# A change to a kernel

A Trainium2 kernel in raw Bass. Each change is traced through the code before it is run; then its result is given, and at the end why.

## The inputs

From the reference program:

~~~python
kernel_name = 'mk_flamingo_gated_d2_seqx_r4_f86d08'
~~~

The reference program's inputs, by name, type and shape:

~~~text
x: float32 [16, 100, 256]
ctx_768: float32 [16, 361, 192]
g_xattn: float32 [2]
g_ffn: float32 [2]
L0_xattn_Wq: float32 [256, 256]
L0_xattn_bq: float32 [256]
L0_xattn_Wk: float32 [192, 256]
L0_xattn_bk: float32 [256]
L0_xattn_Wv: float32 [192, 256]
L0_xattn_bv: float32 [256]
L0_xattn_W1: float32 [256, 512]
L0_xattn_b1: float32 [512]
L0_xattn_W2: float32 [512, 256]
L0_xattn_b2: float32 [256]
L0_ffn_Wq: float32 [256, 512]
L0_ffn_bq: float32 [512]
L0_ffn_bn_gamma: float32 [64]
L0_ffn_bn_beta: float32 [64]
L0_ffn_sub_key0: float32 [32, 32]
L0_ffn_sub_key1: float32 [32, 32]
L0_ffn_expert_down: float32 [256, 256]
L0_ffn_expert_up: float32 [256, 256]
L1_xattn_Wq: float32 [256, 512]
L1_xattn_Wk: float32 [192, 512]
L1_xattn_Wv: float32 [192, 512]
L1_xattn_Wo: float32 [512, 256]
L1_xattn_bo: float32 [256]
L1_ffn_w1: float32 [8, 256, 1024]
L1_ffn_w2: float32 [8, 1024, 256]
~~~

## The kernel

This version passes the check below. Parts that the changes do not touch are left out, as marked.

~~~python
from contextlib import ExitStack
import concourse.bass as bass
from concourse import mybir
F32 = mybir.dt.float32
BF16 = mybir.dt.bfloat16
F32R = mybir.dt.float32r
ALU = mybir.AluOpType
ACT = mybir.ActivationFunctionType
AX = mybir.AxisListType
B, S, D = 16, 100, 256
M, DC = 361, 192
DT = DC - 128
MP = M + 1
KEY0, VAL0, KEY1, VAL1 = (slice(0, 256), slice(256, 512), slice(512, 1024), slice(1024, 1536))
H0, D0 = 16, 16
H1, D1 = 8, 64
HID = 512
MSTART = [0, 128, M - 128]
OVERLAP = 2 * 128 - MSTART[2]
TOP, NKEY, NEXP = 4, 32, 256
# ... lines 21 to 23 left out
def program(nc, x, ctxT, g_xattn, g_ffn, Wq0, bq0, Wk0, bk0, Wv0, bv0, W1, b1, W2, b2, Wqf, bqf, gamma, beta,
            key0, key1, downT, up, Wq1, Wk1, Wv1, Wo1, bo1, w1T, w2, out):
    with ExitStack() as stack:
        def sb(name, shape, dt=F32):
            return stack.enter_context(nc.sbuf_tensor(name, shape, dt))
        def sem(name):
            return stack.enter_context(nc.semaphore(name))
        psum = stack.enter_context(nc.psum_tensor("psum", [128, 8, 512], F32))
        def bank(n, *dims, parts=128, dt=F32):
            size = 1
            for d in dims:
                size *= d
            ap = psum[0:parts, n, 0:size] if dt == F32 else psum[0:parts, n, :].bitcast(dt)[:, 0:size]
            if len(dims) == 1:
                return ap
            names = " ".join("abc"[:len(dims)])
            return ap.rearrange(f"p ({names}) -> p {names}", **{n: d for n, d in zip("abc", dims)})
        ups = sb("ups", [128, 2, D])
        wq1 = sb("wq1", [128, 2, HID])
        wctx = sb("wctx", [128, 4, 1536], F32R)
        wo1 = sb("wo1", [128, 4, D])
        bq0s = sb("bq0s", [128, 2]); bk0s = sb("bk0s", [128, 2]); bqfs = sb("bqfs", [128, 4])
        bv0b = sb("bv0b", [128, D]); bv0m = sb("bv0m", [128, D])
        b1b = sb("b1b", [S, HID]); b2b = sb("b2b", [S, D]); bo1b = sb("bo1b", [S, D])
        gb2 = sb("gb2", [S, D]); gbo = sb("gbo", [S, D])
        gate = sb("gate", [128, 4]); tgate = sb("tgate", [128, 4])
        gam = sb("gam", [128, 1]); bet = sb("bet", [128, 1])
        ident = sb("ident", [128, 128]); identb = sb("identb", [128, 128], BF16)
        negones = sb("negones", [96, 128], BF16)
# ... lines 53 to 57 left out
        lastmask = sb("lastmask", [128, 1])
        samedim = sb("samedim", [128, 128])
        half = sb("half", [128, 1])
        eps = sb("eps", [S, 1]); scratch = sb("scratch", [1, 1])
        xs = sb("xs", [S, B, D])
        hidden = sb("hidden", [S, B, NEXP])
        qall = sb("qall", [128, 4, B * S])
        qstat = sb("qstat", [128, 4, B, 6])
        prod = sb("prod", [128, 2, D])
        ctx = sb("ctx", [128, 2, MP])
        cparts = sb("cparts", [128, 4, MP], F32R)
        stat = sb("stat", [S, 2, 6]); mv = sb("mv", [S, 2, 2]); rstd = sb("rstd", [S, 2, 1]); vare = sb("vare", [S, 2, 1])
        xl = sb("xl", [S, 2, D]); xT = sb("xT", [128, 2, S]); xT2 = sb("xT2", [128, 2, S])
        mx = sb("mx", [S, H0]); parts = sb("parts", [S, 2, 96], BF16); mxb = sb("mxb", [96, 2, 8, S], BF16)
        prob = sb("prob", [128, 4, 3, 4, S])
        oTp = sb("oTp", [128, 4, S]); rden = sb("rden", [S, H0]); o = sb("o", [S, HID]); oT = sb("oT", [128, 4, S])
        early = stack.enter_context(ExitStack())
        def sb1(name, shape, dt=F32):
            return early.enter_context(nc.sbuf_tensor(name, shape, dt))
        wq0 = sb1("wq0", [128, 2, D])
        w1s = sb1("w1s", [128, 2, HID]); w2s = sb1("w2s", [128, 4, D]); wqf = sb1("wqf", [128, 2, HID])
        downs = sb1("downs", [128, 2, NEXP])
        e1 = sb1("e1", [128, 4, D]); e2 = sb1("e2", [128, 4, D])
        qT = sb1("qT", [128, 2, S]); qm = sb1("qm", [128, 2, 2, S])
        qhi = sb1("qhi", [128, 2, 2, S], F32R); qlo = sb1("qlo", [128, 2, 2, S], F32R)
        khi = sb1("khi", [128, 2, MP], F32R); klo = sb1("klo", [128, 2, MP], F32R)
        qstack = sb1("qstack", [96, 2, 4, 2, S], F32R); kstack = sb1("kstack", [96, 2, 4, MP], F32R)
        v0 = sb1("v0", [128, 3, H0, 32])
# ... lines 86 to 89 left out
        ring_full = [sem(f"ring_full{i}") for i in range(4)]
        ring_free = [sem(f"ring_free{i}") for i in range(4)]
        st_full = [sem(f"st_full{i}") for i in range(2)]
        st_free = [sem(f"st_free{i}") for i in range(2)]
        o_full = sem("o_full"); o_free = sem("o_free")
        tail_full = sem("tail_full"); tail_free = sem("tail_free")
        ln1_stat = sem("ln1_stat"); ln1_var = sem("ln1_var"); ln1_eps = sem("ln1_eps"); ln1_rstd = sem("ln1_rstd"); xl1_ready = sem("xl1_ready")
        ln2_stat = sem("ln2_stat"); ln2_var = sem("ln2_var"); ln2_eps = sem("ln2_eps"); ln2_rstd = sem("ln2_rstd"); xl2_ready = sem("xl2_ready")
        q_masked = sem("q_masked"); q_hi = sem("q_hi"); q_lo = sem("q_lo"); k_hi = sem("k_hi")
        qstack_loaded = sem("qstack_loaded"); kstack_loaded = sem("kstack_loaded"); padded = sem("padded")
        wparts_ready = sem("wparts_ready"); wstage_loaded = sem("wstage_loaded"); halves = sem("halves")
        ctx_hi = sem("ctx_hi"); ctx_lo = sem("ctx_lo"); ctx_mix = sem("ctx_mix")
        biased = sem("biased"); parts_hi = sem("parts_hi"); parts_ready = sem("parts_ready")
        rden_ready = sem("rden_ready"); qstat_done = sem("qstat_done"); mul_done = sem("mul_done")
# ... lines 104 to 117 stand in the diff
        chunk = [slice(m, m + 128) for m in MSTART]
        PASSES = [(0, 0), (0, 1), (1, 0), (2, 2), (3, 3)]
        def split_hi(act, n, loaded_sem, hi):
            act.wait_ge(loaded_sem, 48 * n + 48)
            nc.scalar.activation(cparts[:, 0, :], ctx[:, 0, :], ACT.Identity).then_inc(hi, 1)
            nc.scalar.activation(cparts[:, 3, :], ctx[:, 1, :], ACT.Identity).then_inc(hi, 1)
        def split_lo(pool, n, hi, lo):
            pool.wait_ge(hi, 2 * n + 2)
            nc.gpsimd.tensor_tensor(cparts[:, 1, :], ctx[:, 0, :], cparts[:, 0, :].bitcast(F32), ALU.subtract).then_inc(lo, 1)
        def split_mix(dve, n, hi, mix):
            dve.wait_ge(hi, 2 * n + 2)
            nc.vector.scalar_tensor_tensor(cparts[:, 2, :], cparts[:, 3, :].bitcast(F32), negupper[:], ctx[:, 1, :], ALU.mult,
                                           ALU.add).then_inc(mix, 1)
        def load_context(eng, b, done):
            eng.dma_start(ctx[:, 0, 0:M], ctxT[b, 0:128, :]).then_inc(done, 16)
            for i in range(2):
                eng.dma_start(ctx[64 * i:64 * i + 64, 1, 0:M], ctxT[b, 128:DC, :]).then_inc(done, 16)
        wstage = prob[:].rearrange("p g m h s -> p (g m h s)")[:, 0:2 * 1536].rearrange("p (k n) -> p k n", k=2)
        with nc.Block() as block:
            @block.sync
            def _(sp):
                sp.dma_start(xs[:], x.rearrange("b s d -> s b d")).then_inc(x_loaded, 16)
                def load_experts(b):
                    sp.dma_start(e1[:], w1T[b]).then_inc(e_loaded, 16)
                    sp.dma_start(e2[:], w2[b]).then_inc(e_loaded, 16)
# ... lines 143 to 156 left out
                load_experts(0)
# ... lines 158 to 161 left out
                sp.dma_start(bo1b[:], bo1.partition_broadcast(S)).then_inc(loaded, 16)
                for w, src in ((ups, up), (wq1, Wq1), (wo1, Wo1)):
                    sp.dma_start(w[:], src.rearrange("(k p) n -> p k n", p=128)).then_inc(late_loaded, 16)
# ... lines 165 to 193 stand in the diff
            def _(pool):
                for t in (ident, identb, samedim, parts, partmask):
                    nc.gpsimd.memset(t[:], 0.0).then_inc(zeroed, 1)
                for t in (quads, headmask1, ones4, lastmask, v0):
                    nc.gpsimd.memset(t[:], 1.0).then_inc(zeroed, 1)
                nc.gpsimd.memset(ctx[:, :, M:MP], 0.0).then_inc(padded, 1)
                nc.gpsimd.memset(negupper[:], -1.0).then_inc(zeroed, 1)
                nc.gpsimd.memset(negones[:], -1.0).then_inc(consts_ready, 1)
# ... lines 202 to 227 left out
                select(lastmask[:], [[0, 1]], -OVERLAP, ALU.is_ge, 0.0)
                select(v0[:, 2, :, :].rearrange("p h d -> p (h d)"), [[0, H0 * 32]], -OVERLAP, ALU.is_ge, 0.0)
                pool.wait_ge(loaded, NLOADED)
                pool.wait_ge(gates_ready, 1)
                nc.gpsimd.tensor_scalar(gb2[:], b2b[:], tgate[0:S, 0:1], None, ALU.mult).then_inc(consts_ready, 1)
# ... lines 233 to 253 stand in the diff
                        nc.gpsimd.tensor_tensor(vare[:, 1, :], mv[:, 1, 1:2], eps[:], ALU.add).then_inc(ln2_eps, 1)
# ... lines 255 to 262 stand in the diff
                step(B - 1, True, True, False)
                step(B, False, True, False)
            @block.scalar
            def _(act):
                act.wait_ge(loaded, NLOADED)
                nc.scalar.activation(tgate[:], gate[:], ACT.Tanh).then_inc(gates_ready, 1)
                act.wait_ge(wstage_loaded, 12 * 16)
                nc.scalar.activation(wctx[:, 0, :], wstage[:, 0, :], ACT.Identity).then_inc(wparts_ready, 1)
                nc.scalar.activation(wctx[:, 2, :], wstage[:, 1, :], ACT.Identity).then_inc(wparts_ready, 1)
                act.wait_ge(padded, 1)
# ... lines 273 to 309 stand in the diff
                step(B - 1, True, True, False)
                step(B, False, True, False)
            @block.vector
            def _(dve):
# ... lines 314 to 324 left out
                def norm(b, k, stat_sem, var_sem, rstd_sem, ready):
                    carry()
                    nc.vector.bn_stats(stat[:, k, :], xs[:, b, :]).then_inc(stat_sem, 1)
                    dve.wait_ge(stat_sem, b + 1)
                    carry()
                    nc.vector.bn_aggr(mv[:, k, :], stat[:, k, :]).then_inc(var_sem, 1)
                def norm_apply(b, k, rstd_sem, ready):
# ... lines 332 to 394 stand in the diff
                        nc.vector.reduce_max(mx[:, i:i + 1], bank(bk, M, parts=S), AX.X).then_inc(ring_free[bk], 1)
                    def split(c):
                        for i in range(4):
                            bk, n = ring(f"s{8 * c + 4 + i}", b)
                            dve.wait_ge(ring_free[bk], n + 1)
                        nc.vector.tensor_copy(parts[:, c, 0:8], mx[:, 8 * c:8 * c + 8]).then_inc(parts_hi, 1)
                        dve.wait_ge(parts_hi, 2 * b + c + 1)
                        nc.vector.tensor_tensor(parts[:, c, 32:40], mx[:, 8 * c:8 * c + 8], parts[:, c, 0:8],
                                                ALU.subtract).then_inc(parts_ready, 1)
                    def spread(c):
                        k, n = stb(f"m{c}", b)
                        dve.wait_ge(st_full[k], n + 1)
                        nc.vector.tensor_tensor(mxb[:, c, :, :],
# ... lines 408 to 439 stand in the diff
                step(B - 1, True, True, False)
                step(B, False, True, False)
            @block.tensor
            def _(pe):
                pe.wait_ge(loaded, NLOADED)
# ... lines 445 to 522 stand in the diff
                        for g in range(4):
# ... lines 524 to 576 stand in the diff
                            for k in range(2):
                                last = nc.tensor.matmul(bank(7, 4, S)[:, mo, :], wqf[:, k, 128 * mo:128 * mo + 128], xT2[:, k, :],
# ... lines 579 to 613 stand in the diff
        keys = sb("keys", [128, NKEY]); keysq = sb("keysq", [128, NKEY]); keyn = sb("keyn", [128, 1]); keyr = sb("keyr", [128, 1])
        keyd = sb("keyd", [128, 128]); keyT = sb("keyT", [128, 128])
        keys_loaded = sem("keys_loaded"); agg_ready = sem("agg_ready"); mean_summed = sem("mean_summed"); bn_step = sem("bn_step")
# ... lines 617 to 825 left out
                def norm(b, k, stat_sem, var_sem):
                    carry()
                    nc.vector.bn_stats(stat[:, k, :], xs[:, b, :]).then_inc(stat_sem, 1)
                    dve.wait_ge(stat_sem, b + 1)
                    carry()
                    nc.vector.bn_aggr(mv[:, k, :], stat[:, k, :]).then_inc(var_sem, 1)
                def norm_apply(b, k, rstd_sem, ready):
                    dve.wait_ge(rstd_sem, b + 1)
                    nc.vector.tensor_scalar(xl[:, k, :], xs[:, b, :], mv[:, k, 0:1], rstd[:, k, :], ALU.subtract,
                                            ALU.mult).then_inc(ready, 1)
# ... lines 836 to 932 left out
                    def project(name, dst, pairs):
                        k, n = a3(name, b)
                        need(pe, a_free[k], n)
                        for j in range(len(pairs)):
                            last = nc.tensor.matmul(dst(k), pairs[j][0], pairs[j][1], start=j == 0, stop=j == len(pairs) - 1)
                        last.then_inc(a_full[k], 1)
                    def keys_of(c):
                        project(f"k{c}", lambda k: bank(k, MP), [(wctx[:, w, KEY1.start + 128 * c:KEY1.start + 128 * c + 128], cparts[:, x, :]) for w, x in PASSES])
                    def values_of(mc):
                        project(f"v{mc}", lambda k: bank(k, HID), [(cparts[:, x, chunk[mc]], wctx[:, w, VAL1]) for w, x in PASSES])
# ... lines 943 to 1079 left out
~~~

## The check

Each version is built for the chip and then run in the instruction-level simulator with its race detector on. The run must end, and the outputs must be finite and agree with the reference within bounds. A version can fail by a data race, a semaphore race, a deadlock, NaN or inf, wrong values, a read of memory that it has not written, or a refusal by the build. The simulator fills memory that was never written with NaN and refuses most reads of bytes that still belong to an earlier tile.

## Change 1, to the kernel above

~~~diff
--- before.py
+++ after.py
@@ -104,14 +104,19 @@
         def need(eng, s, value):
             if not isinstance(value, int) or value > 0:
                 eng.wait_ge(s, value)
-        RING = {n: i for i, n in enumerate(["k0", "k1", "xT", "q", "v0", "v1", "v2", "prod"] + [f"s{i}" for i in range(H0)])}
-        ST = {n: i for i, n in enumerate([n for c in range(2) for n in [f"m{c}"] + [f"t{6 * c + i}" for i in range(6)]])}
+        NEXT = ["k0", "k1", "xT", "q"]
+        RING = ["v0", "v1", "v2", "prod", "s0", "s1", "s2", "s3", "s4", "s5", "k0", "s6", "s7", "k1", "s8", "s9", "xT", "s10", "s11",
+                "q", "s12", "s13", "s14", "s15"]
+        ST = ["m0", "t0", "t1", "t2", "m1"] + [f"t{i}" for i in range(3, 12)]
         TAIL = {n: i for i, n in enumerate(["nat", "oT", "h", "hT", "y", "x2T", "qf", "down"])}
         def ring(name, b):
-            i = RING[name]
-            return i % 4, b * (len(RING) // 4) + i // 4
+            if isinstance(b, int) and b < 0:
+                return NEXT.index(name), 0
+            order = RING if not isinstance(b, int) or b < B - 1 else [n for n in RING if n not in NEXT]
+            i = order.index(name)
+            return i % 4, b * (len(RING) // 4) + i // 4 + 1
         def stb(name, b):
-            i = ST[name]
+            i = ST.index(name)
             return i % 2, b * (len(ST) // 2) + i // 2
         def tail(name, b):
             return b * len(TAIL) + TAIL[name]
@@ -165,29 +170,34 @@
                 for i in range(2):
                     sp.dma_start(gam[64 * i:64 * i + 64, :], gamma.rearrange("(p a) -> p a", a=1)).then_inc(late_loaded, 16)
                     sp.dma_start(bet[64 * i:64 * i + 64, :], beta.rearrange("(p a) -> p a", a=1)).then_inc(late_loaded, 16)
-                def step(b, more):
-                    if more:
-                        sp.wait_ge(ctx_lo, b + 1)
-                        sp.wait_ge(ctx_mix, b + 1)
-                        load_context(sp, b + 1, ctx_loaded)
-                    bk, n = ring("k1", b)
-                    sp.wait_ge(ring_free[bk], n + 1)
+                def load_stacks():
                     for a, part in enumerate((khi, khi, klo)):
                         for q in range(4):
                             sp.dma_start(kstack[32 * a:32 * a + 32, :, q, :].bitcast(F32),
                                          part[32 * q:32 * q + 32, :, :].bitcast(F32)).then_inc(kstack_loaded, 16)
-                    sp.wait_ge(q_lo, b + 1)
                     for a, part in enumerate((qhi, qlo, qhi)):
                         for q in range(4):
                             sp.dma_start(qstack[32 * a:32 * a + 32, :, q, :, :].bitcast(F32),
                                          part[32 * q:32 * q + 32, :, :, :].bitcast(F32)).then_inc(qstack_loaded, 16)
-                    if more:
-                        bk, n = ring("prod", b)
-                        sp.wait_ge(ring_full[bk], n + 1)
-                        load_experts(b + 1)
-                with sp.Fori(0, B - 1) as b:
+                def next_context(b):
+                    sp.wait_ge(ctx_lo, b)
+                    sp.wait_ge(ctx_mix, b)
+                    load_context(sp, b, ctx_loaded)
+                def step(b, two_more):
+                    bk, n = ring("prod", b)
+                    sp.wait_ge(ring_full[bk], n + 1)
+                    load_experts(b + 1)
+                    sp.wait_ge(q_lo, b + 2)
+                    if two_more:
+                        next_context(b + 2)
+                    sp.wait_ge(o_full, b + 1)
+                    load_stacks()
+                next_context(1)
+                sp.wait_ge(q_lo, 1)
+                load_stacks()
+                with sp.Fori(0, B - 2) as b:
                     step(b, True)
-                step(B - 1, False)
+                step(B - 2, False)
                 sp.wait_ge(late_loaded, 7 * 16)
             NLOADED = 14 * 16
             @block.gpsimd
@@ -233,21 +243,26 @@
                 nc.gpsimd.tensor_scalar(gbo[:], bo1b[:], tgate[0:S, 1:2], None, ALU.mult).then_inc(consts_ready, 1)
                 nc.gpsimd.tensor_scalar(bv0m[:], bv0b[:], lastmask[:], None, ALU.mult).then_inc(consts_ready, 1)
                 pool.wait_ge(consts_ready, 6)
+                def root1(b):
+                    pool.wait_ge(ln1_var, b + 1)
+                    nc.gpsimd.tensor_tensor(vare[:, 0, :], mv[:, 0, 1:2], eps[:], ALU.add).then_inc(ln1_eps, 1)
+                    pool.wait_ge(ln1_eps, b + 1)
+                    nc.gpsimd.tensor_tensor(rstd[:, 0, :], vare[:, 0, :], half[0:S, :], ALU.pow).then_inc(ln1_rstd, 1)
+                def bias_residual(b):
+                    pool.wait_ge(xl1_ready, b + 1)
+                    nc.gpsimd.tensor_tensor(xs[:, b, :], xs[:, b, :], gb2[:], ALU.add).then_inc(biased, 1)
+                def mask_queries(b):
+                    bk, n = ring("q", b - 1)
+                    pool.wait_ge(ring_free[bk], n + 1)
+                    nc.gpsimd.tensor_tensor(
+                        qm[:], qT[:].unsqueeze(2).broadcast_to([128, 2, 2, S]),
+                        pairmask[:].unsqueeze(1).unsqueeze(3).broadcast_to([128, 2, 2, S]), ALU.mult).then_inc(q_masked, 1)
+                    pool.wait_ge(q_hi, b + 1)
+                    nc.gpsimd.tensor_tensor(qlo[:], qm[:], qhi[:].bitcast(F32), ALU.subtract).then_inc(q_lo, 1)
                 def step(b, attn, after, more):
-                    if attn:
-                        pool.wait_ge(ln1_var, b + 1)
-                        nc.gpsimd.tensor_tensor(vare[:, 0, :], mv[:, 0, 1:2], eps[:], ALU.add).then_inc(ln1_eps, 1)
-                        pool.wait_ge(ln1_eps, b + 1)
-                        nc.gpsimd.tensor_tensor(rstd[:, 0, :], vare[:, 0, :], half[0:S, :], ALU.pow).then_inc(ln1_rstd, 1)
-                        pool.wait_ge(xl1_ready, b + 1)
-                        nc.gpsimd.tensor_tensor(xs[:, b, :], xs[:, b, :], gb2[:], ALU.add).then_inc(biased, 1)
-                        bk, n = ring("q", b)
-                        pool.wait_ge(ring_free[bk], n + 1)
-                        nc.gpsimd.tensor_tensor(
-                            qm[:], qT[:].unsqueeze(2).broadcast_to([128, 2, 2, S]),
-                            pairmask[:].unsqueeze(1).unsqueeze(3).broadcast_to([128, 2, 2, S]), ALU.mult).then_inc(q_masked, 1)
-                        pool.wait_ge(q_hi, b + 1)
-                        nc.gpsimd.tensor_tensor(qlo[:], qm[:], qhi[:].bitcast(F32), ALU.subtract).then_inc(q_lo, 1)
+                    if more:
+                        root1(b + 1)
+                        split_lo(pool, b + 1, ctx_hi, ctx_lo)
                     if after:
                         t = b - 1
                         pool.wait_ge(ln2_var, t + 1)
@@ -255,8 +270,12 @@
                         pool.wait_ge(ln2_eps, t + 1)
                         nc.gpsimd.tensor_tensor(rstd[:, 1, :], vare[:, 1, :], half[0:S, :], ALU.pow).then_inc(ln2_rstd, 1)
                     if more:
-                        split_lo(pool, b + 1, ctx_hi, ctx_lo)
+                        bias_residual(b + 1)
+                        mask_queries(b + 1)
                 split_lo(pool, 0, ctx_hi, ctx_lo)
+                root1(0)
+                bias_residual(0)
+                mask_queries(0)
                 step(0, True, False, True)
                 with pool.Fori(1, B - 1) as b:
                     step(b, True, True, True)
@@ -273,37 +292,49 @@
                 def drain_tail(name, b, dst, src, func=ACT.Copy):
                     act.wait_ge(tail_full, tail(name, b) + 1)
                     nc.scalar.activation(dst, src, func).then_inc(tail_free, 1)
+                def round_keys(b, c):
+                    bk, n = ring(f"k{c}", b - 1)
+                    act.wait_ge(ring_full[bk], n + 1)
+                    nc.scalar.activation(khi[:, c, :], bank(bk, MP), ACT.Identity, bias=bk0s[:, c:c + 1]).then_inc(k_hi, 1)
+                def drain_xT(b):
+                    bk, n = ring("xT", b - 1)
+                    act.wait_ge(ring_full[bk], n + 1)
+                    nc.scalar.activation(xT[:], bank(bk, 2, S), ACT.Copy).then_inc(ring_free[bk], 1)
+                def round_queries(b):
+                    act.wait_ge(q_masked, b + 1)
+                    nc.scalar.activation(qhi[:], qm[:], ACT.Identity).then_inc(q_hi, 1)
                 def step(b, attn, after, more):
                     t = b - 1
-                    if attn:
-                        for c in range(2):
-                            bk, n = ring(f"k{c}", b)
-                            act.wait_ge(ring_full[bk], n + 1)
-                            nc.scalar.activation(khi[:, c, :], bank(bk, MP), ACT.Identity, bias=bk0s[:, c:c + 1]).then_inc(k_hi, 1)
-                        bk, n = ring("xT", b)
-                        act.wait_ge(ring_full[bk], n + 1)
-                        nc.scalar.activation(xT[:], bank(bk, 2, S), ACT.Copy).then_inc(ring_free[bk], 1)
-                        act.wait_ge(q_masked, b + 1)
-                        nc.scalar.activation(qhi[:], qm[:], ACT.Identity).then_inc(q_hi, 1)
                     if after:
                         drain_tail("oT", t, oT[:, 0:2, :], bank(7, 2, S))
-                        drain_tail("hT", t, hT[:], bank(7, 4, S), ACT.Relu)
-                        drain_tail("x2T", t, xT2[:], bank(7, 2, S))
-                        drain_tail("down", t, hidden[:, t, :], bank(7, NEXP, parts=S))
                     if more:
                         bk, n = ring("v2", b)
                         act.wait_ge(ring_full[bk], n + 1)
                         split_hi(act, b + 1, ctx_loaded, ctx_hi)
-                    if attn:
-                        for g in range(4):
-                            for mc in range(3):
-                                sb_, n = stb(f"t{3 * g + mc}", b)
-                                act.wait_ge(st_full[sb_], n + 1)
-                                nc.scalar.activation(prob[:, g, mc, :, :], bank(4 + sb_, 4, S), ACT.Exp,
-                                                     scale=D0 ** -0.5).then_inc(st_free[sb_], 1)
+                    if after:
+                        drain_tail("hT", t, hT[:], bank(7, 4, S), ACT.Relu)
+                        drain_tail("x2T", t, xT2[:], bank(7, 2, S))
+                    if more:
+                        round_keys(b + 1, 0)
+                        round_keys(b + 1, 1)
+                        drain_xT(b + 1)
+                    if after:
+                        drain_tail("down", t, hidden[:, t, :], bank(7, NEXP, parts=S))
+                    if attn:
+                        for i in range(12):
+                            sb_, n = stb(f"t{i}", b)
+                            act.wait_ge(st_full[sb_], n + 1)
+                            nc.scalar.activation(prob[:, i // 3, i % 3, :, :], bank(4 + sb_, 4, S), ACT.Exp,
+                                                 scale=D0 ** -0.5).then_inc(st_free[sb_], 1)
+                            if more and i == 3:
+                                round_queries(b + 1)
                         act.wait_ge(o_full, b + 1)
                         nc.scalar.activation(oTp[:], bank(6, 4, S), ACT.Copy).then_inc(o_free, 1)
                 split_hi(act, 0, ctx_loaded, ctx_hi)
+                for c in range(2):
+                    round_keys(0, c)
+                drain_xT(0)
+                round_queries(0)
                 step(0, True, False, True)
                 with act.Fori(1, B - 1) as b:
                     step(b, True, True, True)
@@ -332,63 +363,29 @@
                     dve.wait_ge(rstd_sem, b + 1)
                     nc.vector.tensor_scalar(xl[:, k, :], xs[:, b, :], mv[:, k, 0:1], rstd[:, k, :], ALU.subtract,
                                             ALU.mult).then_inc(ready, 1)
+                def key_remainder(b, c):
+                    bk, n = ring(f"k{c}", b - 1)
+                    dve.wait_ge(k_hi, 2 * b + c + 1)
+                    nc.vector.scalar_tensor_tensor(klo[:, c, :], bank(bk, MP), bk0s[:, c:c + 1], khi[:, c, :].bitcast(F32),
+                                                   ALU.add, ALU.subtract).then_inc(ring_free[bk], 1)
+                def bias_queries(b):
+                    bk, n = ring("q", b - 1)
+                    dve.wait_ge(ring_full[bk], n + 1)
+                    nc.vector.tensor_tensor(qT[:], bank(bk, 2, S), bq0s[:].unsqueeze(2).broadcast_to([128, 2, S]),
+                                            ALU.add).then_inc(ring_free[bk], 1)
                 def step(b, attn, after, more):
                     t = b - 1
-                    if attn:
-                        norm(b, 0, ln1_stat, ln1_var, ln1_rstd, xl1_ready)
-                        norm_apply(b, 0, ln1_rstd, xl1_ready)
-                        for c in range(2):
-                            bk, n = ring(f"k{c}", b)
-                            dve.wait_ge(k_hi, 2 * b + c + 1)
-                            nc.vector.scalar_tensor_tensor(klo[:, c, :], bank(bk, MP), bk0s[:, c:c + 1], khi[:, c, :].bitcast(F32),
-                                                           ALU.add, ALU.subtract).then_inc(ring_free[bk], 1)
-                        bk, n = ring("q", b)
+                    def drain_values(mc):
+                        bk, n = ring(f"v{mc}", b)
                         dve.wait_ge(ring_full[bk], n + 1)
-                        nc.vector.tensor_tensor(qT[:], bank(bk, 2, S), bq0s[:].unsqueeze(2).broadcast_to([128, 2, S]),
-                                                ALU.add).then_inc(ring_free[bk], 1)
-                    if after:
-                        dve.wait_ge(tail_full, tail("nat", t) + 1)
-                        nat = bank(7, H0, 32, parts=S)
-                        nc.vector.reciprocal(rden[:], nat[:, :, D0]).then_inc(rden_ready, 1)
-                        dve.wait_ge(rden_ready, t + 1)
-                        nc.vector.tensor_tensor(o[:, 0:D].rearrange("p (h d) -> p h d", h=H0), nat[:, :, 0:D0],
-                                                rden[:].unsqueeze(2).broadcast_to([S, H0, D0]), ALU.mult).then_inc(tail_free, 1)
-                        dve.wait_ge(tail_full, tail("h", t) + 1)
-                        nc.vector.tensor_tensor(h[:], bank(7, HID, parts=S), b1b[:], ALU.add).then_inc(tail_free, 1)
-                    if attn:
-                        for mc in range(3):
-                            bk, n = ring(f"v{mc}", b)
-                            dve.wait_ge(ring_full[bk], n + 1)
-                            src = bank(bk, H0, D0)
-                            if mc < 2:
-                                nc.vector.tensor_tensor(v0[:, mc, :, 0:D0], src, bv0b[:].rearrange("p (h d) -> p h d", h=H0),
-                                                        ALU.add).then_inc(ring_free[bk], 1)
-                            else:
-                                nc.vector.scalar_tensor_tensor(v0[:, mc, :, 0:D0], src, lastmask[:],
-                                                               bv0m[:].rearrange("p (h d) -> p h d", h=H0), ALU.mult,
-                                                               ALU.add).then_inc(ring_free[bk], 1)
-                            if mc == 1 and after:
-                                dve.wait_ge(tail_full, tail("y", t) + 1)
-                                dve.wait_ge(biased, t + 1)
-                                nc.vector.scalar_tensor_tensor(xs[:, t, :], bank(7, D, parts=S), tgate[0:S, 0:1], xs[:, t, :],
-                                                               ALU.mult, ALU.add).then_inc(tail_free, 1)
-                                dve.wait_ge(tail_free, tail("y", t) + 1)
-                                norm(t, 1, ln2_stat, ln2_var, ln2_rstd, xl2_ready)
-                        bk, n = ring("prod", b)
-                        dve.wait_ge(ring_full[bk], n + 1)
-                        if isinstance(b, int) and b == 0:
-                            nc.vector.tensor_copy(prod[:], bank(bk, 2, D)).then_inc(ring_free[bk], 1)
+                        src = bank(bk, H0, D0)
+                        if mc < 2:
+                            nc.vector.tensor_tensor(v0[:, mc, :, 0:D0], src, bv0b[:].rearrange("p (h d) -> p h d", h=H0),
+                                                    ALU.add).then_inc(ring_free[bk], 1)
                         else:
-                            nc.vector.tensor_tensor(prod[:], bank(bk, 2, D), prod[:], ALU.add).then_inc(ring_free[bk], 1)
-                    elif after:
-                        dve.wait_ge(tail_full, tail("y", t) + 1)
-                        dve.wait_ge(biased, t + 1)
-                        nc.vector.scalar_tensor_tensor(xs[:, t, :], bank(7, D, parts=S), tgate[0:S, 0:1], xs[:, t, :],
-                                                       ALU.mult, ALU.add).then_inc(tail_free, 1)
-                        dve.wait_ge(tail_free, tail("y", t) + 1)
-                        norm(t, 1, ln2_stat, ln2_var, ln2_rstd, xl2_ready)
-                    if after:
-                        norm_apply(t, 1, ln2_rstd, xl2_ready)
+                            nc.vector.scalar_tensor_tensor(v0[:, mc, :, 0:D0], src, lastmask[:],
+                                                           bv0m[:].rearrange("p (h d) -> p h d", h=H0), ALU.mult,
+                                                           ALU.add).then_inc(ring_free[bk], 1)
                     def maxima(i):
                         bk, n = ring(f"s{i}", b)
                         dve.wait_ge(ring_full[bk], n + 1)
@@ -408,32 +405,83 @@
                                                 bank(4 + k, S, parts=96, dt=BF16).unsqueeze(1).broadcast_to([96, 8, S]),
                                                 partmask[:].unsqueeze(2).broadcast_to([96, 8, S]), ALU.mult).then_inc(st_free[k], 1)
                     if attn:
-                        for i in range(6):
+                        drain_values(0)
+                    if after:
+                        dve.wait_ge(tail_full, tail("nat", t) + 1)
+                        nat = bank(7, H0, 32, parts=S)
+                        nc.vector.reciprocal(rden[:], nat[:, :, D0]).then_inc(rden_ready, 1)
+                        dve.wait_ge(rden_ready, t + 1)
+                        nc.vector.tensor_tensor(o[:, 0:D].rearrange("p (h d) -> p h d", h=H0), nat[:, :, 0:D0],
+                                                rden[:].unsqueeze(2).broadcast_to([S, H0, D0]), ALU.mult).then_inc(tail_free, 1)
+                    if attn:
+                        drain_values(1)
+                        drain_values(2)
+                    if more:
+                        norm(b + 1, 0, ln1_stat, ln1_var, ln1_rstd, xl1_ready)
+                    if after:
+                        dve.wait_ge(tail_full, tail("h", t) + 1)
+                        nc.vector.tensor_tensor(h[:], bank(7, HID, parts=S), b1b[:], ALU.add).then_inc(tail_free, 1)
+                    if more:
+                        split_mix(dve, b + 1, ctx_hi, ctx_mix)
+                        norm_apply(b + 1, 0, ln1_rstd, xl1_ready)
+                    if attn:
+                        bk, n = ring("prod", b)
+                        dve.wait_ge(ring_full[bk], n + 1)
+                        if isinstance(b, int) and b == 0:
+                            nc.vector.tensor_copy(prod[:], bank(bk, 2, D)).then_inc(ring_free[bk], 1)
+                        else:
+                            nc.vector.tensor_tensor(prod[:], bank(bk, 2, D), prod[:], ALU.add).then_inc(ring_free[bk], 1)
+                    if after:
+                        dve.wait_ge(tail_full, tail("y", t) + 1)
+                        dve.wait_ge(biased, t + 1)
+                        nc.vector.scalar_tensor_tensor(xs[:, t, :], bank(7, D, parts=S), tgate[0:S, 0:1], xs[:, t, :],
+                                                       ALU.mult, ALU.add).then_inc(tail_free, 1)
+                        dve.wait_ge(tail_free, tail("y", t) + 1)
+                        norm(t, 1, ln2_stat, ln2_var, ln2_rstd, xl2_ready)
+                    if attn:
+                        maxima(0)
+                        maxima(1)
+                    if after:
+                        norm_apply(t, 1, ln2_rstd, xl2_ready)
+                    if attn:
+                        for i in range(2, 6):
                             maxima(i)
                     if after:
                         dve.wait_ge(tail_full, tail("qf", t) + 1)
                         nc.vector.tensor_tensor(qall[:, :, bass.ts(t, S)], bank(7, 4, S), bqfs[:].unsqueeze(2).broadcast_to([128, 4, S]),
                                                 ALU.add).then_inc(tail_free, 1)
                     if attn:
+                        if more:
+                            key_remainder(b + 1, 0)
                         maxima(6)
                         maxima(7)
                         split(0)
+                        if more:
+                            key_remainder(b + 1, 1)
+                        maxima(8)
+                        maxima(9)
+                    if attn:
+                        maxima(10)
+                        maxima(11)
+                        if more:
+                            bias_queries(b + 1)
+                        spread(0)
+                        for i in range(12, 16):
+                            maxima(i)
+                        split(1)
                     if after:
                         dve.wait_ge(tail_free, tail("qf", t) + 1)
                         carry()
                         for c in range(4):
                             nc.vector.bn_stats(qstat[:, c, t, :], qall[:, c, bass.ts(t, S)]).then_inc(qstat_done, 1)
                     if attn:
-                        for i in range(8, 12):
-                            maxima(i)
-                        spread(0)
-                        for i in range(12, 16):
-                            maxima(i)
-                        split(1)
                         spread(1)
-                    if more:
-                        split_mix(dve, b + 1, ctx_hi, ctx_mix)
                 split_mix(dve, 0, ctx_hi, ctx_mix)
+                norm(0, 0, ln1_stat, ln1_var, ln1_rstd, xl1_ready)
+                norm_apply(0, 0, ln1_rstd, xl1_ready)
+                for c in range(2):
+                    key_remainder(0, c)
+                bias_queries(0)
                 step(0, True, False, True)
                 with dve.Fori(1, B - 1) as b:
                     step(b, True, True, True)
@@ -445,78 +493,82 @@
                 pe.wait_ge(consts_ready, 6)
                 pe.wait_ge(selected, 16)
                 pe.wait_ge(wparts_ready, 5)
-                def step(b, attn, after):
+                def project(name, b, dst, pairs):
+                    bk, n = ring(name, b)
+                    need(pe, ring_free[bk], n)
+                    for j in range(len(pairs)):
+                        lhs, rhs = pairs[j]
+                        last = nc.tensor.matmul(dst(bk), lhs, rhs, start=j == 0, stop=j == len(pairs) - 1)
+                    last.then_inc(ring_full[bk], 1)
+                def keys(b, c):
+                    pe.wait_ge(ctx_lo, b + 1)
+                    pe.wait_ge(ctx_mix, b + 1)
+                    cols = slice(KEY0.start + 128 * c, KEY0.start + 128 * c + 128)
+                    project(f"k{c}", b - 1, lambda k: bank(k, MP), [(wctx[:, w, cols], cparts[:, x, :]) for w, x in PASSES])
+                def transpose_x(b):
+                    bk, n = ring("xT", b - 1)
+                    need(pe, ring_free[bk], n)
+                    pe.wait_ge(xl1_ready, b + 1)
+                    for k in range(2):
+                        last = nc.tensor.transpose(bank(bk, 2, S)[:, k, :], xl[:, 0, 128 * k:128 * k + 128], ident[0:S, 0:S])
+                    last.then_inc(ring_full[bk], 1)
+                def queries(b):
+                    xbk, xn = ring("xT", b - 1)
+                    bk, n = ring("q", b - 1)
+                    need(pe, ring_free[bk], n)
+                    pe.wait_ge(ring_free[xbk], xn + 1)
+                    for mo in range(2):
+                        for k in range(2):
+                            last = nc.tensor.matmul(bank(bk, 2, S)[:, mo, :], wq0[:, k, 128 * mo:128 * mo + 128], xT[:, k, :],
+                                                    start=k == 0, stop=k == 1)
+                    last.then_inc(ring_full[bk], 1)
+                def step(b, attn, after, more):
                     t = b - 1
-                    def open_ring(name):
-                        bk, n = ring(name, b)
-                        need(pe, ring_free[bk], n)
-                        return bk
                     def open_tail(name):
                         need(pe, tail_free, tail(name, t))
-                        return 7
-                    def scores(i):
-                        bk = open_ring(f"s{i}")
-                        c, hd = divmod(i, 8)
-                        nc.tensor.matmul(bank(bk, MP, parts=S), qstack[:, c, hd // 2, hd % 2, :], kstack[:, c, hd // 2, :], start=True,
-                                         stop=True).then_inc(ring_full[bk], 1)
+                    def scores(*heads):
+                        for i in heads:
+                            bk, n = ring(f"s{i}", b)
+                            need(pe, ring_free[bk], n)
+                            c, hd = divmod(i, 8)
+                            nc.tensor.matmul(bank(bk, MP, parts=S), qstack[:, c, hd // 2, hd % 2, :], kstack[:, c, hd // 2, :],
+                                             start=True, stop=True).then_inc(ring_full[bk], 1)
                     def put_parts(c):
                         k, n = stb(f"m{c}", b)
                         need(pe, st_free[k], n)
                         pe.wait_ge(parts_ready, 2 * b + c + 1)
                         nc.tensor.transpose(bank(4 + k, S, parts=96, dt=BF16), parts[:, c, :], identb[0:S, 0:S]).then_inc(st_full[k], 1)
-                    def tscores(g):
+                    def tscores(i):
+                        g, mc = divmod(i, 3)
                         c = g // 2
                         hs = slice(4 * (g % 2), 4 * (g % 2) + 4)
-                        k, n = stb(f"m{c}", b)
+                        if mc == 0 and g % 2 == 0:
+                            k, n = stb(f"m{c}", b)
+                            pe.wait_ge(st_free[k], n + 1)
+                        k, n = stb(f"t{i}", b)
+                        need(pe, st_free[k], n)
+                        dst = bank(4 + k, 4 * S)
+                        nc.tensor.matmul(dst, negones[:], mxb[:, c, hs, :].rearrange("p h s -> p (h s)"), start=True, stop=False)
+                        for a in range(2):
+                            q = 2 * (g % 2) + a
+                            last = nc.tensor.matmul(dst[:, 2 * S * a:2 * S * a + 2 * S], kstack[:, c, q, chunk[mc]],
+                                                    qstack[:, c, q, :, :].rearrange("p a s -> p (a s)"), start=False, stop=a == 1)
+                        last.then_inc(st_full[k], 1)
+                    def values(i):
+                        g, mc = divmod(i, 3)
+                        if i == 0:
+                            need(pe, o_free, b)
+                        k, n = stb(f"t{i}", b)
                         pe.wait_ge(st_free[k], n + 1)
-                        for mc in range(3):
-                            k, n = stb(f"t{3 * g + mc}", b)
-                            need(pe, st_free[k], n)
-                            dst = bank(4 + k, 4 * S)
-                            nc.tensor.matmul(dst, negones[:], mxb[:, c, hs, :].rearrange("p h s -> p (h s)"), start=True, stop=False)
-                            for i in range(2):
-                                q = 2 * (g % 2) + i
-                                last = nc.tensor.matmul(dst[:, 2 * S * i:2 * S * i + 2 * S], kstack[:, c, q, chunk[mc]],
-                                                        qstack[:, c, q, :, :].rearrange("p a s -> p (a s)"), start=False, stop=i == 1)
-                            last.then_inc(st_full[k], 1)
-                    def values(g):
-                        if g == 0:
-                            need(pe, o_free, b)
-                        for mc in range(3):
-                            k, n = stb(f"t{3 * g + mc}", b)
-                            pe.wait_ge(st_free[k], n + 1)
-                            for j in range(4):
-                                last = nc.tensor.matmul(psum[32 * j:32 * j + 32, 6, g * S:(g + 1) * S], v0[:, mc, 4 * g + j, :],
-                                                        prob[:, g, mc, j, :], start=mc == 0, stop=mc == 2)
-                        if g == 3:
+                        for j in range(4):
+                            last = nc.tensor.matmul(psum[32 * j:32 * j + 32, 6, g * S:(g + 1) * S], v0[:, mc, 4 * g + j, :],
+                                                    prob[:, g, mc, j, :], start=mc == 0, stop=mc == 2)
+                        if i == 11:
                             last.then_inc(o_full, 1)
-                    def project(name, dst, pairs):
-                        bk = open_ring(name)
-                        for j in range(len(pairs)):
-                            lhs, rhs = pairs[j]
-                            last = nc.tensor.matmul(dst(bk), lhs, rhs, start=j == 0, stop=j == len(pairs) - 1)
-                        last.then_inc(ring_full[bk], 1)
-                    def value_pairs(mc):
-                        return [(cparts[:, x, chunk[mc]], wctx[:, w, VAL0]) for w, x in PASSES]
-                    if attn:
-                        pe.wait_ge(ctx_lo, b + 1)
-                        pe.wait_ge(ctx_mix, b + 1)
-                        for c in range(2):
-                            cols = slice(KEY0.start + 128 * c, KEY0.start + 128 * c + 128)
-                            project(f"k{c}", lambda k: bank(k, MP), [(wctx[:, w, cols], cparts[:, x, :]) for w, x in PASSES])
-                        pe.wait_ge(xl1_ready, b + 1)
-                        bk = open_ring("xT")
-                        for k in range(2):
-                            last = nc.tensor.transpose(bank(bk, 2, S)[:, k, :], xl[:, 0, 128 * k:128 * k + 128], ident[0:S, 0:S])
-                        last.then_inc(ring_full[bk], 1)
-                        xbk, n = ring("xT", b)
-                        bk = open_ring("q")
-                        pe.wait_ge(ring_free[xbk], n + 1)
-                        for mo in range(2):
-                            for k in range(2):
-                                last = nc.tensor.matmul(bank(bk, 2, S)[:, mo, :], wq0[:, k, 128 * mo:128 * mo + 128], xT[:, k, :],
-                                                        start=k == 0, stop=k == 1)
-                        last.then_inc(ring_full[bk], 1)
+                    def values_of(mc):
+                        project(f"v{mc}", b, lambda k: bank(k, D), [(cparts[:, x, chunk[mc]], wctx[:, w, VAL0]) for w, x in PASSES])
+                    if attn:
+                        values_of(0)
                     if after:
                         pe.wait_ge(o_free, t + 1)
                         open_tail("nat")
@@ -524,53 +576,60 @@
                             last = nc.tensor.transpose(bank(7, 4, 128, parts=S)[:, g, :], oTp[:, g, :], ident[:])
                         last.then_inc(tail_full, 1)
                     if attn:
-                        project("v0", lambda k: bank(k, D), value_pairs(0))
+                        values_of(1)
+                        values_of(2)
                     if after:
                         open_tail("oT")
                         for k in range(2):
                             last = nc.tensor.transpose(bank(7, 2, S)[:, k, :], o[:, 128 * k:128 * k + 128], ident[0:S, 0:S])
                         last.then_inc(tail_full, 1)
-                    if attn:
-                        project("v1", lambda k: bank(k, D), value_pairs(1))
+                    def expert_product(mo):
+                        bk, n = ring("prod", b)
+                        if mo == 0:
+                            pe.wait_ge(e_loaded, 32 * b + 32)
+                            need(pe, ring_free[bk], n)
+                        for k in range(4):
+                            last = nc.tensor.matmul(bank(bk, 2, D)[:, mo, :], e1[:, k, 128 * mo:128 * mo + 128], e2[:, k, :],
+                                                    start=k == 0, stop=k == 3)
+                        if mo == 1:
+                            last.then_inc(ring_full[bk], 1)
+                    if attn:
+                        expert_product(0)
                     if after:
                         open_tail("h")
                         for k in range(2):
                             last = nc.tensor.matmul(bank(7, HID, parts=S), oT[:, k, :], w1s[:, k, :], start=k == 0, stop=k == 1)
                         last.then_inc(tail_full, 1)
                     if attn:
-                        project("v2", lambda k: bank(k, D), value_pairs(2))
+                        expert_product(1)
                     if after:
                         open_tail("hT")
                         for k in range(4):
                             last = nc.tensor.transpose(bank(7, 4, S)[:, k, :], h[:, 128 * k:128 * k + 128], ident[0:S, 0:S])
                         last.then_inc(tail_full, 1)
                     if attn:
-                        pe.wait_ge(e_loaded, 32 * b + 32)
-                        bk = open_ring("prod")
-                        for mo in range(2):
-                            for k in range(4):
-                                last = nc.tensor.matmul(bank(bk, 2, D)[:, mo, :], e1[:, k, 128 * mo:128 * mo + 128], e2[:, k, :],
-                                                        start=k == 0, stop=k == 3)
-                        last.then_inc(ring_full[bk], 1)
+                        pe.wait_ge(kstack_loaded, 12 * 16 * (b + 1))
+                        pe.wait_ge(qstack_loaded, 12 * 16 * (b + 1))
+                        scores(0, 1)
                     if after:
                         open_tail("y")
                         for k in range(4):
                             last = nc.tensor.matmul(bank(7, D, parts=S), hT[:, k, :], w2s[:, k, :], start=k == 0, stop=k == 3)
                         last.then_inc(tail_full, 1)
                     if attn:
-                        pe.wait_ge(kstack_loaded, 12 * 16 * (b + 1))
-                        pe.wait_ge(qstack_loaded, 12 * 16 * (b + 1))
-                        for i in range(4):
-                            scores(i)
+                        scores(2, 3, 4, 5)
+                    if more:
+                        keys(b + 1, 0)
+                    if attn:
+                        scores(6, 7)
                     if after:
                         pe.wait_ge(xl2_ready, t + 1)
                         open_tail("x2T")
                         for k in range(2):
                             last = nc.tensor.transpose(bank(7, 2, S)[:, k, :], xl[:, 1, 128 * k:128 * k + 128], ident[0:S, 0:S])
                         last.then_inc(tail_full, 1)
-                    if attn:
-                        scores(4)
-                        scores(5)
+                    if more:
+                        keys(b + 1, 1)
                     if after:
                         open_tail("qf")
                         for mo in range(4):
@@ -579,35 +638,41 @@
                                                         start=k == 0, stop=k == 1)
                         last.then_inc(tail_full, 1)
                     if attn:
-                        for i in range(6, 9):
-                            scores(i)
+                        scores(8, 9)
+                    if more:
+                        transpose_x(b + 1)
+                    if attn:
+                        scores(10, 11)
                     if after:
                         open_tail("down")
                         for k in range(2):
                             last = nc.tensor.matmul(bank(7, NEXP, parts=S), xT2[:, k, :], downs[:, k, :], start=k == 0, stop=k == 1)
                         last.then_inc(tail_full, 1)
-                    if attn:
-                        for i in range(9, 12):
-                            scores(i)
+                    if more:
+                        queries(b + 1)
+                    if attn:
                         put_parts(0)
-                        for i in range(12, 16):
-                            scores(i)
+                        scores(12, 13, 14, 15)
                         for mc in range(3):
                             bk, n = ring(f"v{mc}", b)
                             pe.wait_ge(ring_free[bk], n + 1)
-                        tscores(0)
-                        tscores(1)
-                        put_parts(1)
-                        values(0)
-                        tscores(2)
-                        values(1)
-                        tscores(3)
-                        values(2)
-                        values(3)
-                step(0, True, False)
-                with pe.Fori(1, B) as b:
-                    step(b, True, True)
-                step(B, False, True)
+                        for i in range(12):
+                            if i == 3:
+                                put_parts(1)
+                            tscores(i)
+                            if i >= 2:
+                                values(i - 2)
+                        values(10)
+                        values(11)
+                for c in range(2):
+                    keys(0, c)
+                transpose_x(0)
+                queries(0)
+                step(0, True, False, True)
+                with pe.Fori(1, B - 1) as b:
+                    step(b, True, True, True)
+                step(B - 1, True, True, False)
+                step(B, False, True, False)
         early.close()
         agg = sb("agg", [128, 4, 2]); mean = sb("mean", [128, 1]); dev = sb("dev", [128, 4]); spreads = sb("spreads", [128, 4])
         varq = sb("varq", [128, 1]); rstdq = sb("rstdq", [128, 1]); qscale = sb("qscale", [128, 1]); qshift = sb("qshift", [128, 1])
~~~

### Trace

1. Hunks in order.
   - `ring`: RING becomes a 24-name order over PSUM banks 0-3, with a prologue case for b = -1 and a filtered order at b = 15. ST is reordered over banks 4-5.
   - sync: the `kstack`/`qstack` loads move behind `o_full`, and the context loads run one element ahead.
   - gpsimd: `root1`, `bias_residual`, `mask_queries` and `split_lo` work on b+1.
   - scalar: `round_keys`, `drain_xT` and `round_queries` work on b+1, placed before or inside the exps.
   - vector: norm, key remainder and query bias work on b+1. `split_mix` moves up and qstat moves later.
   - tensor: keys/xT/q of b+1 are woven among the scores. The expert product is cut in two, and tscores/values interleave by single i.
   - No tile or semaphore is added.

2. Ring by hand. The prologue gives k0, k1, xT, q = banks 0-3, n=0. At b=0:
   - v0, v1, v2, prod use banks 0-3 with n=1; s0-s3 use n=2.
   - n=3: s4 bank 0, s5 bank 1, k0 bank 2, s6 bank 3.
   - n=4: s7 bank 0, k1 bank 1, s8 bank 2, s9 bank 3.
   - n=5: xT bank 0, s10 bank 1, s11 bank 2, q bank 3.
   - n=6: s12-s15.

   PE issues v0, v1, v2, product, `scores(0, 1)`, `scores(2, 3, 4, 5)`, keys 0, `scores(6, 7)`, keys 1, `scores(8, 9)`, xT, `scores(10, 11)`, q, `scores(12, 13, 14, 15)`. That is exactly the list. b=1 starts at n=7 and b=14 ends at n=90.

3. Does the last trip count on correctly? At b=15 the order has 20 names, but the base is still `b * (len(RING) // 4)` = 90, so v0 has n=91. Bank 0 has been freed 1 + 15*6 = 91 times by then. s15 is i=19, bank 3, n=95. Calls for b+1 use `ring(.., b + 1 - 1)`, the full order for 0 to 14. Since `project` and `scores` wait for n frees before opening, increments of one bank's semaphores from ACT and DVE are serial. No wait can be met by the wrong increment.

4. ST: m0, t0, t1, t2, m1, t3...t11 is 14 names, 7 per bank. PE issues `put_parts(0)`, tscores 0-2, then `put_parts(1)` at `i == 3`. m1 is bank 4, n=7b+2 and t4 is bank 4, n=7b+3, so t4 waits for spread(1). The m1 wait now sits only at i=6, and `mxb[:, 1]` is first read there. For g=1 the m0 wait was taken at i=0. All match.

5. Can the vector and tensor queues block each other? A middle trip, DVE side:
   - v0, nat, v1, v2 and norm(b+1) need nothing later from PE. `h` needs PE past product half 0, whose experts came from SP in the preceding trip.
   - `split_mix` needs `ctx_hi`. ACT gives it after draining oT and after `ring_full` of v2; context b+1 was loaded in SP's trip b-1.
   - y needs s0, s1, hence banks 0, 1 with v0, v1 freed: done.
   - qf sits behind keys 1, whose bank 1 needs s5 freed; DVE has run `maxima(5)`. x2T needs `norm_apply(t, 1...)`, which stands before `maxima(2)`, and ACT drains x2T before `round_keys`.
   - s8 needs k0 freed, which follows qf. s10 needs k1 freed, after `split(0)`. s11 needs `maxima(8)`, and q needs `maxima(9)` plus ACT's xT drain.
   - s15 needs q freed: `bias_queries` precedes `spread(0)`, and `put_parts(0)` precedes s12 on PE.

   The chain always advances.

6. ACT and Pool. ACT waits for "down" before its exps. PE's down stands after s10, s11, which need k1 freed; ACT has already given `k_hi`. `round_queries` after exp 3 waits for `q_masked`, and Pool gets there through `ring_free` of q and ln2 of t, neither needing an exp of b. SP then sees `q_lo` >= b+2, loads context b+2, and waits for `o_full`. No cycle appears.

7. SP's ends. Its Fori covers b=0..13 and loads contexts 2..15. Context 1 comes from `next_context(1)`. `step(B - 2, False)` loads experts 15 and stacks 15. Stack loads total 1+14+1 = 16, matching `12 * 16 * (b + 1)` at b=15. `sp.wait_ge(q_lo, b + 2)` at b=14 wants 16; Pool runs `mask_queries` 0..15, so it is met.

8. The removed `sp.wait_ge(ring_free[bk], n + 1)` for k1 guarded the read of klo. What orders it now? For b>=1, s8 waits for the k0 free and s10 for the k1 free on PE. Then come q, DVE, Pool and `q_lo`. For the prologue `q_lo` rests on `bias_queries`, which follows both `key_remainder(0, c)` on DVE. The PSUM page calls that queue strict FIFO, and the Vector page says the next op does not start until the pipe is empty, so its completion increment comes after both writes.

9. Is khi/klo/qhi/qlo of b+1 written while the DMA of b still reads? `round_keys(b + 1, 0)` waits for a PE matmul issued after `kstack_loaded` and `qstack_loaded` reached 192(b+1). klo follows `k_hi`; qT, qm, qhi, qlo follow PE's q. The full count means the copies landed, as the DMA page states. kstack itself is overwritten after `o_full` b+1, whose matmul comes after all scores and tscores of b in PE order.

10. cparts and ctx: `split_hi(b+1)` waits for `ring_full` of v2, so all PE reads for b are done. Pool and DVE follow `ctx_hi`. ctx is reloaded only behind `ctx_lo` and `ctx_mix`. xl[:, 0] for b+1 is written after DVE has seen PE pass v2(b), hence after `transpose_x(b)`. mv and rstd for k=0 are rewritten after the earlier norm_apply. xT is rewritten after a later PE transpose.

11. `split(0)` waits on s4, s5, s6, s7, now banks 0, 1, 3, 0. Is bank 2 missed, so that mx column 2 is stale? In the middle trips `key_remainder(b + 1, 0)` comes first. Its `k_hi` wait traces to PE opening bank 2 at n=3 (relative), which waited for the s2 free. In the last trip s4-s7 are banks 0-3 again. `split(1)` waits on s12-s15, all four banks. The column is covered.

12. Accumulation. The product halves share a bank, but half 0 is finished before half 1 sets start, and `h` writes bank 7. The PSUM page says start clears bits, not data, so half 0 stays. In bank 6, values go g by g, mc 0-2, on each quadrant, so no group is open when the next starts. prob is rewritten after ACT saw `o_full` of b-1. v0 is rewritten after `ring_full` of the next v0, behind `values(11)`.

13. `biased`, `ln1_*` and `ln2_*` counts: norm(b+1) yields value b+2 and each waiter asks for its own b+1 with the shifted argument. qstat still waits on `tail_free` of qf. The vector start waits and `carry` are in left-out lines, so nothing is claimed of them. Prologue work on DVE stands after the same start as before.

14. Weighing: no deadlock, unordered pair or wrong count was found. The riskiest new access is the stack DMA reading klo after the k1 wait was removed, closed by `sp.wait_ge(q_lo, 1)` and `sp.wait_ge(q_lo, b + 2)` through the PE and DVE chain. Left-out lines and symbolic wait values leave a small residue. The forecast is a pass.

Verdict before the run: it passes the check (chance of passing: 88 in 100).

### Result

The version passed the check.

## Why change 1 passed

A near version deadlocked:

~~~text
DeadlockException: Deadlock detected!
simulate(): machine quiescent with 14 timeline(s) still parked — deadlock:
  Core 0: PE waits for DVE, DVE waits for ACT, ACT waits for PE.
  The program has branches, so an instruction said to be still to come may never run.
  Core 0: PE is stuck at I-1365 (Matmult, kernel.py:535): ring_free1 (Sem114) is 10 and must be >= 11. DVE I-684 (TensorTensor, kernel.py:384) adds 1 on each pass of its loop, and DVE is stuck in that loop at I-783; 10 more instructions would add to it.
  Core 0: DVE is stuck at I-783 (TensorScalarPtr, kernel.py:370): k_hi (Sem138) is 5 and must be >= 6. ACT I-455 (Activation, kernel.py:298) adds 1 on each pass of its l
~~~

From that version to this one:

~~~diff
--- before.py
+++ after.py
@@ -317,9 +317,8 @@
                     if more:
                         round_keys(b + 1, 0)
-                    if after:
-                        drain_tail("down", t, hidden[:, t, :], bank(7, NEXP, parts=S))
-                    if more:
                         round_keys(b + 1, 1)
                         drain_xT(b + 1)
+                    if after:
+                        drain_tail("down", t, hidden[:, t, :], bank(7, NEXP, parts=S))
                     if attn:
                         for i in range(12):
~~~

The cross-queue order could most easily break in ACT's step, between the K1 rounding and the "down" drain.

PE issues "down" only after `scores(10, 11)`. s10 uses bank 1 at n = 6b+5, right after k1 at n = 6b+4, so it needs k1 freed. Only `key_remainder(b + 1, 1)` frees it, after `dve.wait_ge(k_hi, 2 * b + c + 1)`. ACT must therefore run `round_keys(b + 1, 1)` before it waits for "down". The passing version does, by placing `drain_tail("down", ...)` after both roundings and `drain_xT`.

The near version waited for "down" between the two roundings, and its message fits trip b=1:
- PE needs `ring_free1` >= 11, which is s10 with n = 6+5. The count is 10: 7 frees before the trip, then v1, s1 and s5.
- DVE needs `k_hi` >= 6, that is 2*2+1+1, from the second rounding of element 2.
- ACT waits for PE. The printed text stops before naming its instruction; the "down" wait is the likely one.

The rule comes from the code: each queue takes its waits in order, so an engine must not wait for a PE result issued behind work that needs that engine's own later increment. Trip 0 has `after` false and no "down" wait, which fits the stall first showing at b=1.

The trace in hindsight. The forecast was right. Step 6 decided it: "PE's down stands after s10, s11, which need k1 freed; ACT has already given `k_hi`" is the edge that the near version breaks, though only s10 needs k1 freed directly; s11 needs s8 freed, as step 5 says. Steps 2 and 5 supply its bank numbers, which recount correctly.

Step 8 is false where it says "the next op does not start until the pipe is empty". The Vector page adds that "A next op that is not held starts earlier" and that the drain is no data-visibility fence. The prologue's klo order thus rests on in-order completion in the DVE queue. The simulator accepted it; a chip was not run. The loop trips have PE's explicit `ring_free` waits.

Step 13 left `carry` and the vector start unseen. The pass settles those for the simulator.

To carry over. When drains are reordered among engines that share a ring of PSUM banks, list for each wait the producer's earlier instructions and check that none needs an increment which the waiting engine issues later.
